# A change to a kernel

A Trainium2 kernel in raw Bass. Each change is traced through the code before it is run; then its result is given, and at the end why.

## The inputs

The reference program's inputs, by name, type and shape:

~~~text
x: float32 [32, 256, 128]
adj: float32 [32, 256, 256]
L0_gnn_w_se: float32 [3, 128]
L0_gnn_b_se: float32 [3]
L0_gnn_conv1_w: float32 [128, 128, 1]
L0_gnn_bn1_g: float32 [128]
L0_gnn_bn1_b: float32 [128]
L0_gnn_bn1_m: float32 [128]
L0_gnn_bn1_v: float32 [128]
L0_gnn_conv2_w: float32 [128, 128, 17]
L0_gnn_bn2_g: float32 [128]
L0_gnn_bn2_b: float32 [128]
L0_gnn_bn2_m: float32 [128]
L0_gnn_bn2_v: float32 [128]
L0_gnn_w_msg: float32 [128, 128]
L0_gnn_b_msg: float32 [128]
L0_gnn_w_ih: float32 [384, 256]
L0_gnn_b_ih: float32 [384]
L0_gnn_w_hh: float32 [384, 128]
L0_gnn_b_hh: float32 [384]
~~~

## The kernel

This version passes the check below. Parts that the changes do not touch are left out, as marked.

~~~python
from contextlib import ExitStack
import numpy as np
import concourse.bass as bass
from concourse import mybir
ALU = mybir.AluOpType
ACT = mybir.ActivationFunctionType
F32 = mybir.dt.float32
F32R = mybir.dt.float32r
P = 128
B = 32
N = 256
TAPS = 17
PAD = 8
EPS = 1e-5
GB = 8
NG = B // GB
C = GB * N
PH = 4
# ... lines 19 to 21 left out
CH = 512
NC = C // CH
MB = N // P
NB = CH // P
TG = TAPS // 4
SL = GB * J
QS = SL // NC
KIND = 16
Q = GB // 4
MW = P + 4
# ... lines 32 to 43 left out
IDN = 15
NCST = IDN + P
ISD1, ISD2, SC1, SC2, SH1, SH2, TM1, TM2, BR, BZ, BH, NSC2 = range(12)
NVEC = 12
W1, HHR, HHZ, HHN, ICR, ICZ, ICN, IMR, IMZ, IMN = range(10)
# ... lines 49 to 52 left out
def build(nc, xt_d, xn_d, adj_d, wsm_d, wm_d, wcv_d, cst_d, bmsg_d, out_d):
    with ExitStack() as ctx:
        def sb(name, shape, dt=F32):
            return ctx.enter_context(nc.sbuf_tensor(name, shape, dt))
        def sem(name):
            return ctx.enter_context(nc.semaphore(name))
        x = sb("x", [P, C])
        xs = sb("xs", [P, 2, CH])
        x_hi, x_lo = sb("x_hi", [P, C], F32R), sb("x_lo", [P, C], F32R)
        xn = sb("xn", [P, C // P, P])
        adj = sb("adj", [P, 2, 2, MB, N])
        H = sb("H", [P, PH, SL])
        EF = sb("EF", [P, 2, 10, QS])
        V_hi, V_lo = sb("V_hi", [P, NS, SL], F32R), sb("V_lo", [P, NS, SL], F32R)
        cw_hi = sb("cw_hi", [P, TAPS + NSUM * TG, P], F32R)
        cw_lo = sb("cw_lo", [P, TAPS + NSUM * TG, P], F32R)
        w_hl = sb("w_hl", [P, 2, NW, P], F32R)
        w_hi, w_lo = w_hl[:, 0], w_hl[:, 1]
        wm = sb("wm", [P, MW])
        cst = sb("cst", [P, NCST])
        vec = sb("vec", [P, NVEC])
        bmsg_r = sb("bmsg_r", [P, MW], F32R)
        ones_r = sb("ones_r", [P, P], F32R)
        S = sb("S", [P, Q, MB, 4, 4])
        sq3, sq, sqn = sb("sq3", [P, MB * 4, 3]), sb("sq", [P, MB * 4, 1]), sb("sqn", [P, MB * 4, 1])
        U = sb("U", [P, 2, MB, 4, 32], F32R)
        LR = sb("LR", [P, 2, N], F32R)
        msg = sb("msg", [P, GB, MB, P])
        m_hi, m_lo = sb("m_hi", [P, C], F32R), sb("m_lo", [P, C], F32R)
        c_hi, c_lo = sb("c_hi", [P, C], F32R), sb("c_lo", [P, C], F32R)
        r, z, hn = sb("r", [P, 2, CH]), sb("z", [P, 2, CH]), sb("hn", [P, 2, CH])
        A = [z[:, 0], r[:, 0], z[:, 1], r[:, 1]]
# ... lines 85 to 91 stand in the diff
        P1_later = ef[:, 2 * CH:4 * CH].rearrange("p (c n) -> p c n", c=2)
        S_later = [hn[:, 0, :]] + [ef[:, (j % 2) * CH:(j % 2 + 1) * CH] for j in (1, 2)]
        S_first = [x[:, CH:2 * CH], ef[:, SL:SL + CH], ef[:, 0:CH]]
        E_all = ef[:, 0:4 * SL].rearrange("p (c j) -> p c j", c=4)
        F_one = ef[:, 4 * SL:5 * SL]
        w_first = hn[:, 1, 0:SM]
        w_rest = adj[:, 1, :, :, :].rearrange("p b m n -> p (b m n)")[:, 0:(NW - NF) * P]
        taps = xn
        tapsum = [x[:, i * CH:(i + 1) * CH].rearrange("p (g o) -> p g o", g=TG) for i in range(4)]
        tapsum.append(hn[:, 0, :].rearrange("p (g o) -> p g o", g=TG))
        last_tap = z[:, 1, 0:P].rearrange("p (g o) -> p g o", g=1)
        bmsg = z[0:2, 1, P:P + MW]
        x_first = r
        bank = [ctx.enter_context(nc.psum_tensor(f"bank{i}", [P, CH], F32)) for i in range(8)]
        conv1_bank = bank[0]
        msg_bank = [bank[1], bank[7]]
        lr_bank = [bank[6], bank[1]]
        turn_bank = [bank[6], bank[6], bank[6], bank[0]]
        r_bank, z_bank, in_bank, hn_bank = bank[2], bank[3], bank[4], bank[5]
        dist_bank = bank[2:6]
        nmp_bank = [bank[1], bank[0]]
        conv2_bank = [bank[6], bank[7]]
        conv1_first_bank = [bank[0], bank[2], bank[3], bank[4]]
        lr_first_bank = [bank[5], bank[0]]
        x_loaded = [sem(f"x_loaded{k}") for k in range(NC)]
        x_first_loaded = [sem(f"x_first_loaded{s}") for s in range(2)]
        xs_loaded = [sem(f"xs_loaded{s}") for s in range(2)]
        xn_loaded = [sem(f"xn_loaded{k}") for k in range(NC)]
        adj_loaded = [sem(f"adj_loaded{s}") for s in range(2)]
        out_stored = [sem(f"out_stored{k}") for k in range(NC)]
# ... lines 122 to 144 left out
        gx_done, rhn_done, in_done, z_done = sem("gx_done"), sem("rhn_done"), sem("in_done"), sem("z_done")
        r_ready, hn_ready, z_ready, n_ready = sem("r_ready"), sem("hn_ready"), sem("z_ready"), sem("n_ready")
        gated_ready, narg_ready, diff_ready, f_ready = (
            sem("gated_ready"), sem("narg_ready"), sem("diff_ready"), sem("f_ready"))
        shift_ready, act_out_ready = sem("shift_ready"), sem("act_out_ready")
        turn_done, y_ready = sem("turn_done"), sem("y_ready")
        stats_ready, mv_ready, rstd_ready, out_ready = (
            sem("stats_ready"), sem("mv_ready"), sem("rstd_ready"), sem("out_ready"))
        block = ctx.enter_context(nc.Block())
        def chunk(t, k):
            return t[:, k * CH:(k + 1) * CH]
        def nodes(t, b, mb):
            return t[:, b * N + mb * P:b * N + (mb + 1) * P]
        def both_blocks(bank):
            return bank[:, 0:MB * MW].rearrange("p (m c) -> p m c", m=MB)
        def part(t, s, k):
            return t[:, s, k * QS:(k + 1) * QS]
# ... lines 162 to 172 left out
        def _(sp):
            def load_x(g, k):
                sp.dma_start(chunk(x, k), xt_d[g, :, k * CH:(k + 1) * CH]).then_inc(x_loaded[k], 16)
            def load_xs(g, k):
                sp.dma_start(xs[:, k % 2], xt_d[g, :, k * CH:(k + 1) * CH]).then_inc(xs_loaded[k % 2], 16)
            def load_xn(g, k):
                sp.dma_start(xn[:, NB * k:NB * k + NB, :],
# ... lines 180 to 194 stand in the diff
            sp.dma_start(w_first[:, 0:P], wsm_d[:, 0:P]).then_inc(small_loaded[0], 16)
            load_xs(0, 0)
            sp.dma_start(cst[:, 0:IDN], cst_d[:, 0:IDN]).then_inc(cst_loaded, 16)
            load_xs(0, 1)
            sp.dma_start(wm[:, :], wm_d[:, :]).then_inc(wm_loaded, 16)
            for k in (2, 3):
                sp.dma_start(x_first[:, k - 2], xt_d[0, :, k * CH:(k + 1) * CH]).then_inc(x_first_loaded[k - 2], 16)
            sp.dma_start(bmsg, bmsg_d[:, :]).then_inc(bias_loaded, 16)
            sp.dma_start(taps[:, :, :], wcv_d[:, 0:TAPS - 1, :]).then_inc(taps_loaded, 16)
            sp.dma_start(last_tap, wcv_d[:, TAPS - 1:TAPS, :]).then_inc(taps_loaded, 16)
            sp.dma_start(cst[:, IDN:], cst_d[:, IDN:]).then_inc(idn_loaded, 16)
            load_adj(0, 0)
            sp.dma_start(w_first[:, P:SM], wsm_d[:, P:SM]).then_inc(hhr_loaded, 16)
            sp.dma_start(w_rest, wsm_d[:, SM:]).then_inc(small_loaded[1], 16)
            sp.wait_ge(gatesw_ready, 1)
            load_adj(0, 1)
            load_adj_late(0, 2)
            sp.wait_ge(sum23_ready, 1)
            for k in range(NC):
                load_x(0, k)
            load_adj_late(0, 3)
            sp.wait_ge(cw_ready, NP - 1)
            for k in range(NC):
                load_xn(0, k)
            with sp.Fori(0, NG - 1) as g:
                sp.wait_ge(t_ready, 4)
                for s in range(2):
                    sp.wait_ge(msg_done, 8 * g + 2 * s + 6)
                    load_xs(g + 1, s)
                    sp.wait_ge(a_ready, 8 * g + 2 * s + 6)
                    load_adj(g + 1, s)
                for k in range(NC):
                    if k < 2:
                        sp.wait_ge(msg_done, 8 * g + 2 * k + 10)
                        load_xs(g + 1, k + 2)
                    sp.wait_ge(diff_ready, 4 * g + k + 1)
                    load_x(g + 1, k)
                for pair in range(2, 4):
                    load_adj_late(g + 1, pair)
                for k in range(NC):
                    store(g, k)
# ... lines 236 to 245 stand in the diff
                return nc.tensor.matmul(out, lhs, rhs, start=start, stop=stop, skip_group_check=True)
            def three(out, w_h, w_l, v_h, v_l, start, stop):
                mm(out, w_h, v_h, start=start)
                mm(out, w_h, v_l)
                return mm(out, w_l, v_h, stop=stop)
            def conv1(g, k, first=False):
# ... lines 252 to 255 left out
                three(out[:, :], w_hi[:, W1, :], w_lo[:, W1, :], chunk(x_hi, k), chunk(x_lo, k),
                      True, True).then_inc(conv1_done, 1)
            def messages(g, b, first=False):
# ... lines 259 to 261 left out
                src = x_first[:, k - 2] if first and k >= 2 else xs[:, k % 2]
                rows = bmsg_r[:, :].rearrange("p (o d) -> p o d", o=1).broadcast_to([P, MB, MW])
                mm(out, ones_r[:, :], rows, start=True)
                for mb in range(MB):
                    at = (b % 2) * N + mb * P
                    last = mm(out[:, mb], src[:, at:at + P], wm[:, :], stop=(mb == MB - 1))
                last.then_inc(msg_done, 1)
            def turn_rows(g, q, first=False):
                pe.wait_ge(rows_ready, 2 * g + q + 1)
                out = (lr_first_bank if first else lr_bank)[q]
                for i in range(2):
                    for mb in range(MB):
                        last = nc.tensor.transpose(out[:, i * N + mb * P:i * N + (mb + 1) * P],
                                                   f32(U[:, i, mb]).rearrange("p b k -> p (b k)"), cst[:, IDN:IDN + P])
                last.then_inc(lr_done, 1)
            def distances(g, q):
# ... lines 278 to 280 left out
                for mb in range(MB):
                    for i in range(4):
                        rows = slice(32 * i, 32 * i + KIND)
                        last = mm(dist_bank[i][:, mb * N:(mb + 1) * N], LR[rows, 0, mb * P:(mb + 1) * P],
                                  LR[rows, 1, :], start=True, stop=True)
                        if mb == MB - 1:
                            last.then_inc(dist_done, 1)
            def gather(g, b, first):
# ... lines 289 to 292 left out
                elif b == 2:
                    if first:
                        pe.wait_ge(lr_ready, 2)
                    else:
                        pe.wait_ge(y_ready, 4 * g)
# ... lines 298 to 303 left out
            def conv2(g, n, first):
# ... lines 305 to 317 left out
                if n == 0 and not first:
                    pe.wait_ge(y_ready, 4 * g - 1)
# ... lines 320 to 333 left out
            def mix_stage(g, first):
                for n in range(NP):
# ... lines 336 to 342 left out
                    elif n == 0:
                        turn(g - 1, NC - 1, False)
                        pe.wait_ge(z_ready, 4 * g)
                        pe.wait_ge(hn_ready, 4 * g)
                        pe.wait_ge(narg_ready, 4 * g)
# ... lines 348 to 356 left out
            def gates(g, k, last):
                xk, mk, ck = ((chunk(a, k), chunk(b, k)) for a, b in ((x_hi, x_lo), (m_hi, m_lo), (c_hi, c_lo)))
                def part(out, w, v, start=False, stop=False):
                    return three(out[:, :], w_hi[:, w, :], w_lo[:, w, :], v[0], v[1], start, stop)
                if k >= 1:
                    pe.wait_ge(r_ready, 4 * g + k)
                part(r_bank, HHR, xk, start=True)
                if k >= 1:
                    pe.wait_ge(hn_ready, 4 * g + k)
                part(hn_bank, HHN, xk, start=True, stop=True)
                if k >= 1:
                    pe.wait_ge(z_ready, 4 * g + k)
                part(z_bank, HHZ, xk, start=True).then_inc(gx_done, 1)
                if k == NC - 1 and not last:
                    pe.wait_ge(y_ready, 4 * g + 2)
                    turn_rows(g + 1, 0)
                if k == 0:
                    pe.wait_ge(m_ready, 4 * g + 4)
                part(r_bank, IMR, mk)
                if k >= 1:
                    part(r_bank, ICR, ck, stop=True).then_inc(rhn_done, 1)
                if k == NC - 1 and not last:
                    conv1(g + 1, k)
                part(z_bank, IMZ, mk)
                if k >= 1:
                    pe.wait_ge(narg_ready, 4 * g + k)
                part(in_bank, IMN, mk, start=True)
                if k < NC - 1 and not last:
                    conv1(g + 1, k)
                if k == 0:
                    pe.wait_ge(c_ready, 4 * g + 4)
                    part(r_bank, ICR, ck, stop=True).then_inc(rhn_done, 1)
                part(in_bank, ICN, ck, stop=True).then_inc(in_done, 1)
                part(z_bank, ICZ, ck, stop=True).then_inc(z_done, 1)
            def turn(g, k, last):
                pe.wait_ge(f_ready, 4 * g + k + 1)
                if k == 2 and not last:
                    pe.wait_ge(lr_ready, 2 * g + 3)
                elif k in (1, 2):
                    pe.wait_ge(y_ready, 4 * g + k)
                elif k == NC - 1 and not last:
                    pe.wait_ge(h_ready, 4 * g + 8)
                for j in range(NB):
# ... lines 400 to 415 stand in the diff
            pe.wait_ge(wm_loaded, 16)
            pe.wait_ge(small_ready, 2)
            for b in range(6):
                messages(0, b, True)
            mix_stage(0, True)
            pe.wait_ge(gatesw_ready, 1)
            with pe.Fori(0, NG - 1) as g:
                gru_stage(g, False)
                mix_stage(g + 1, False)
            gru_stage(NG - 1, True)
        @block.scalar
        def _(act):
            def v(c):
                return vec[:, c:c + 1]
            def split_x(g, k, first):
                if first and k >= 2:
                    act.wait_ge(x_first_loaded[k - 2], 16)
                    src = x_first[:, k - 2]
                else:
                    act.wait_ge(xs_loaded[k % 2], 32 * g + 16 * (k // 2) + (16 if first else 0))
                    src = xs[:, k % 2]
                if not first:
                    act.wait_ge(gx_done, 4 * g + k - 3)
                nc.scalar.activation(chunk(x_hi, k), src, ACT.Copy).then_inc(xhi_ready, 1)
            def relu1(g, k, first=False):
                act.wait_ge(conv1_done, 4 * g + k + 1)
                src = (conv1_first_bank[k] if first else conv1_bank)[:, :].rearrange("p (b c i) -> p b c i", b=2, c=PH)
                dst = H[:, :, :].rearrange("p c (b j) -> p b c j", b=GB)[:, 2 * k:2 * k + 2, :, JP:JP + NI]
                nc.scalar.activation(dst, src, ACT.Relu, bias=v(SH1), scale=v(SC1)).then_inc(h_ready, 1)
# ... lines 445 to 449 left out
            def operands(g, q, first=False):
# ... lines 451 to 453 left out
                src = (lr_first_bank if first else lr_bank)[q]
                nc.scalar.activation(LR[:, :, :], src[:, :].rearrange("p (i n) -> p i n", i=2),
# ... lines 456 to 461 left out
            def sums_hi(g, pair):
                act.wait_ge(nmp_done, 8 * g + 2 * pair + 2)
                nc.scalar.activation(chunk(m_hi, pair), nmp_bank[pair % 2][:, :], ACT.Copy).then_inc(mhi_ready, 1)
            def h3_hi(g, k):
                act.wait_ge(h_ready, 4 * g + k + 1)
                nc.scalar.activation(part(V_hi, H3, k), part(H, 3, k), ACT.Copy).then_inc(h3hi_ready, 1)
# ... lines 468 to 471 left out
            def slot_high(slot, src, n):
                act.wait_ge(slot_diff, n)
                nc.scalar.activation(V_hi[:, slot, :], src, ACT.Copy).then_inc(slot_hi, 1)
# ... lines 475 to 478 left out
            def shared(g, j, first):
# ... lines 480 to 484 left out
                src, dst = conv2_bank[(3 * j) % 2][:, :], (S_first if first else S_later)[j]
                nc.scalar.activation(dst, src, ACT.Identity,
                                     bias=(v(SH2) if j == 0 else 0.0), scale=v(SC2)).then_inc(s_ready, 1)
            def relu2(g, c):
                act.wait_ge(t_ready, 4 * g + c + 1)
                nc.scalar.activation(phase(c_hi, c), inner(c), ACT.Relu).then_inc(chi_ready, 1)
            def mix_stage(g, first):
# ... lines 492 to 525 left out
                    slot_high(F3, F_one, 5)
                relu2(g, 0)
                weights(g, 6)
                shared(g, 2, first)
                relu2(g, 1)
                weights(g, 7)
                sums_hi(g, 2)
# ... lines 533 to 546 stand in the diff
                            operands(g + 1, 0)
                    act.wait_ge(rhn_done, 4 * g + k + 1)
                    nc.scalar.activation(r[:, k % 2, :], r_bank[:, :], ACT.Tanh, bias=v(BR), scale=0.5).then_inc(r_ready, 1)
                    nc.scalar.activation(hn[:, k % 2, :], hn_bank[:, :], ACT.Identity, bias=v(BH),
                                         scale=0.5).then_inc(hn_ready, 1)
                    if not last and k in (1, 2):
                        late_hi(g + 1, k - 1)
# ... lines 554 to 561 stand in the diff
                    if not last:
# ... lines 563 to 570 stand in the diff
                split_x(0, k, True)
                if k == 2:
                    act.wait_ge(bn1_ready, 1)
                    relu1(0, 0, True)
            sums = cw_hi[:, TAPS:, :].rearrange("p (s g) o -> p s g o", g=TG)
            def sum_hi(s):
# ... lines 577 to 579 left out
            def gates_hi():
                act.wait_ge(hhr_loaded, 16)
                nc.scalar.activation(w_hi[:, 1:NF, :], w_first[:, P:SM].rearrange("p (a b) -> p a b", b=P), ACT.Copy)
                act.wait_ge(small_loaded[1], 16)
                nc.scalar.activation(w_hi[:, NF:, :], w_rest.rearrange("p (a b) -> p a b", b=P),
# ... lines 585 to 613 left out
            with act.Fori(0, NG - 1) as g:
                gru_stage(g, False)
                mix_stage(g + 1, False)
            gru_stage(NG - 1, True)
        @block.gpsimd
        def _(pool):
            def rsqrt(dst, src, eps, n):
                shape = [P, dst.shape[1]]
                nc.gpsimd.tensor_tensor(dst, src, eps.broadcast_to(shape), ALU.add).then_inc(eps_added, 1)
                pool.wait_ge(eps_added, n)
                return nc.gpsimd.tensor_tensor(dst, dst, pconst[:, 2:3].broadcast_to(shape), ALU.pow)
# ... lines 625 to 627 left out
            def step(dst, a, b, op):
                nc.gpsimd.tensor_tensor(dst, a, b, op).then_inc(pool_step, 1)
                steps[0] += 1
                pool.wait_ge(pool_step, steps[0])
            for c, value in enumerate((EPS, 4.0 * EPS, -0.5, 0.5, -1.0)):
                nc.gpsimd.memset(pconst[:, c:c + 1], value).then_inc(pconst_ready, 1)
            pool.wait_ge(pconst_ready, 5)
            pool.wait_ge(cst_loaded, 16)
            rsqrt(pair(vec, ISD1), pair(cst, V1), pconst[:, 0:1], 1).then_inc(eps_added, 1)
            pool.wait_ge(eps_added, 2)
            step(pair(vec, SC1), pair(vec, ISD1), pair(cst, G1), ALU.mult)
            step(pair(vec, TM1), pair(vec, SC1), pair(cst, M1), ALU.mult)
            nc.gpsimd.tensor_tensor(pair(vec, SH1), pair(cst, B1), pair(vec, TM1), ALU.subtract).then_inc(bn1_ready, 1)
            pool.wait_ge(bn1_ready, 1)
            half_c = pconst[:, 3:4]
            step(pair(vec, TM1), pair(cst, BIR), pair(cst, BHR), ALU.add)
            step(pair(vec, BR), pair(vec, TM1), half_c.broadcast_to([P, 2]), ALU.mult)
            nc.gpsimd.tensor_tensor(vec[:, BH:BH + 1], cst[:, BHN:BHN + 1], half_c, ALU.mult).then_inc(vec_ready, 1)
            pool.wait_ge(taps_loaded, 32)
            t = taps[:, :, :].rearrange("p (g k) o -> p g k o", k=4)
            for i, a, b in ((1, 0, 2), (2, 1, 3)):
                nc.gpsimd.tensor_tensor(tapsum[i], t[:, :, a, :], t[:, :, b, :], ALU.add).then_inc(pool_sums_ready, 1)
            def chunk_rstd(g, k):
                pool.wait_ge(mv_ready, 4 * g + k + 1)
                rsqrt(rstd[:, NB * k:NB * k + NB], mv[:, NB * k:NB * k + NB, 1], pconst[:, 1:2],
                      4 * g + k + 3).then_inc(rstd_ready, 1)
            with pool.Fori(0, NG - 1) as g:
                for k in range(NC):
# ... lines 656 to 667 stand in the diff
            def step(ins):
                steps[0] += 1
                ins.then_inc(setup_step, 1)
                dve.wait_ge(setup_step, steps[0])
            def v(c):
                return vec[:, c:c + 1]
            def con(c, n=P):
                return cst[0:n, c:c + 1]
            TT, TS, STT = nc.vector.tensor_tensor, nc.vector.tensor_scalar, nc.vector.scalar_tensor_tensor
            def setup_small():
                rows = H[:, :, :].rearrange("p c (b j) -> p (c b) j", b=GB)
                nc.vector.memset(rows[:, :, 0:JP], 0.0)
                nc.vector.memset(rows[:, :, JP + NI:J], 0.0)
                nc.vector.memset(f32(U[:, :, :, :, :]), 0.0)
                nc.vector.memset(f32(ones_r[:, :]), 0.0)
                step(nc.vector.memset(f32(bmsg_r[:, :]), 0.0))
                nc.vector.memset(f32(ones_r[0:2, :]), 1.0)
                nc.vector.memset(f32(U[:, 0, :, :, SQH + 2:SQL + 3]), 1.0)
                step(nc.vector.memset(f32(U[:, 1, :, :, SQH:SQL + 1]), 1.0))
                dve.wait_ge(whi_ready, 1)
                TT(w_lo[:, 0, :], w_first[:, 0:P], f32(w_hi[:, 0, :]), ALU.subtract).then_inc(small_ready, 1)
            def setup_messages():
                dve.wait_ge(bias_loaded, 16)
                step(nc.vector.tensor_copy(bmsg_r[0:2, :], bmsg))
                dve.wait_ge(cst_loaded, 16)
                STT(bmsg_r[0:2, :], f32(bmsg_r[0:2, :]), con(KNM, 2), bmsg, ALU.mult,
                    ALU.add).then_inc(small_ready, 1)
            def setup_bias():
                dve.wait_ge(vec_ready, 1)
                step(TS(v(NSC2), v(SC2), -1.0, None, ALU.mult))
            def setup_sum(i, a, b):
                t = taps[:, :, :].rearrange("p (g k) o -> p g k o", k=4)
                return TT(tapsum[i], t[:, :, a, :], t[:, :, b, :], ALU.add)
            def setup_gates_lo():
                dve.wait_ge(whi_ready, 2)
                TT(w_lo[:, 1:NF, :], w_first[:, P:SM].rearrange("p (a b) -> p a b", b=P), f32(w_hi[:, 1:NF, :]),
                   ALU.subtract)
                TT(w_lo[:, NF:, :], w_rest.rearrange("p (a b) -> p a b", b=P), f32(w_hi[:, NF:, :]),
                   ALU.subtract).then_inc(gatesw_ready, 1)
            lo_sums, hi_sums = (c[:, TAPS:, :].rearrange("p (s g) o -> p s g o", g=TG) for c in (cw_lo, cw_hi))
            def setup_sum_lo(s, n):
                dve.wait_ge(cwhi_ready, n)
                return TT(lo_sums[:, s], tapsum[s], f32(hi_sums[:, s]), ALU.subtract)
            def setup_last_tap_lo(n):
                dve.wait_ge(cwhi_ready, n)
                return TT(cw_lo[:, TAPS - 1:TAPS, :], last_tap, f32(cw_hi[:, TAPS - 1:TAPS, :]),
                          ALU.subtract)
            def setup_taps_lo(f, n):
                dve.wait_ge(cwhi_ready, n)
                dst, src, hi = (t[:, 0:TAPS - 1, :].rearrange("p (g k) o -> p g k o", k=4)[:, :, f]
                                for t in (cw_lo, taps, cw_hi))
                return TT(dst, src, f32(hi), ALU.subtract)
            def split_x(g, k, first):
                dve.wait_ge(xhi_ready, 4 * g + k + 1)
                src = x_first[:, k - 2] if first and k >= 2 else xs[:, k % 2]
                TT(chunk(x_lo, k), src, f32(chunk(x_hi, k)), ALU.subtract).then_inc(x_ready, 1)
            def shifted(a, n, q):
                flat = H[:, :, :].rearrange("p a b -> p (a b)")
                at = a * SL + q * QS + 1
                return flat[:, at:at + n * SL].rearrange("p (a b) -> p a b", a=n)[:, :, 0:QS]
            def early_differences(g, k):
                dve.wait_ge(h_ready, 4 * g + k + 1)
                TT(EF[:, k % 2, 8, :], part(H, 2, k), part(H, 3, k), ALU.subtract)
                TT(EF[:, k % 2, 9, :], part(H, 3, k), shifted(0, 1, k)[:, 0], ALU.subtract).then_inc(d_ready, 1)
            def h3_lo(g, k):
                dve.wait_ge(h3hi_ready, 4 * g + k + 1)
                TT(part(V_lo, H3, k), part(H, 3, k), f32(part(V_hi, H3, k)), ALU.subtract).then_inc(h3_ready, 1)
            def d_lo(g, k):
                cols = slice(k * QS, (k + 1) * QS)
                dve.wait_ge(vahi_ready, 4 * g + k + 1)
                TT(V_lo[:, D2:D3 + 1, cols], EF[:, k % 2, 8:10, :], f32(V_hi[:, D2:D3 + 1, cols]),
                   ALU.subtract).then_inc(va_ready, 1)
            def slots_e_low():
                TT(E_all[:, 0:2], H[:, 0:2, :], H[:, 2:4, :], ALU.subtract)
            def slots_e_high():
                flat = H[:, :, :].rearrange("p a b -> p (a b)")
                TT(E_all[:, 2:4], H[:, 2:4, :], flat[:, 1:2 * SL + 1].rearrange("p (a b) -> p a b", a=2),
                   ALU.subtract).then_inc(slot_diff, 1)
            def slot_f(c, used):
                dve.wait_ge(slot_lo if used else slot_diff, used or 1)
                nxt = E_all[:, c + 1] if c < 3 else ef[:, 1:SL + 1]
                TT(F_one, E_all[:, c], nxt, ALU.subtract).then_inc(slot_diff, 1)
            def slot_low(slot, src, n):
                dve.wait_ge(slot_hi, n)
                TT(V_lo[:, slot, :], src, f32(V_hi[:, slot, :]), ALU.subtract).then_inc(slot_lo, 1)
            def late_differences_e(g, k):
                cols = slice(k * QS, (k + 1) * QS)
                TT(EF[:, k % 2, 0:2, :], H[:, 0:2, cols], H[:, 2:4, cols], ALU.subtract)
                TT(EF[:, k % 2, 2:4, :], H[:, 2:4, cols], shifted(0, 2, k), ALU.subtract).then_inc(e_ready, 1)
            def late_differences_f(g, k):
# ... lines 758 to 760 left out
                TT(EF[:, k % 2, 4:7, :], EF[:, k % 2, 0:3, :], EF[:, k % 2, 1:4, :], ALU.subtract).then_inc(ef_ready, 1)
            def late_lo(g, k):
# ... lines 763 to 765 left out
                TT(V_lo[:, E1:E3 + 1, cols], odd_e(k), f32(V_hi[:, E1:E3 + 1, cols]),
                   ALU.subtract).then_inc(vb_ready, 1)
            def rows(g, q, first=False):
                dve.wait_ge(msg_ready, 8 * g + 4 * q + 4)
                if not first or q == 1:
                    dve.wait_ge(lr_done, 2 * g + q)
                s = S[:, q].rearrange("p m b c -> p (m b) c")[:, :, 0:3]
                s2 = s.rearrange("p e (o c) -> p e o c", o=1).broadcast_to([P, MB * 4, 2, 3])
                left, right = (U[:, i].rearrange("p m b k -> p (m b) k") for i in range(2))
                hi, lo = (left[:, :, c:c + 6].rearrange("p e (o c) -> p e o c", o=2) for c in (0, 6))
                twice = right[:, :, 0:12].rearrange("p e (o h c) -> p e o h c", o=2, h=2)
                at = 6 * g + 3 * q
                nc.vector.tensor_copy(hi, s2)
                TT(sq3[:, :, :], s, s, ALU.mult).then_inc(rows_step, 1)
                dve.wait_ge(rows_step, at + 1)
                TT(lo, s2, f32(hi), ALU.subtract)
                TS(twice[:, :, :, 0, :], f32(hi), 2.0, None, ALU.mult)
                TT(sq[:, :, :], sq3[:, :, 0:1], sq3[:, :, 1:2], ALU.add).then_inc(rows_step, 1)
                dve.wait_ge(rows_step, at + 2)
                TS(twice[:, :, :, 1, :], f32(lo), 2.0, None, ALU.mult)
                for dst in (sqn[:, :, :], left[:, :, SQH:SQH + 1], right[:, :, SQH + 2:SQH + 3]):
                    last = STT(dst, sq[:, :, :], -1.0, sq3[:, :, 2:3], ALU.mult, ALU.subtract)
                last.then_inc(rows_step, 1)
                dve.wait_ge(rows_step, at + 3)
                TT(left[:, :, SQL:SQL + 1], sqn[:, :, :], f32(left[:, :, SQH:SQH + 1]), ALU.subtract)
                TT(right[:, :, SQL + 2:SQL + 3], sqn[:, :, :], f32(right[:, :, SQH + 2:SQH + 3]),
                   ALU.subtract).then_inc(rows_ready, 1)
            def mask(g, b):
# ... lines 794 to 796 left out
                TT(A[b % 4], A[b % 4], adj[:, b // 2 % 2, b % 2].rearrange("p m n -> p (m n)"),
                   ALU.mult).then_inc(a_ready, 1)
            def sums_lo(g, pair):
                dve.wait_ge(mhi_ready, 4 * g + pair + 1)
                TT(chunk(m_lo, pair), nmp_bank[pair % 2][:, :], f32(chunk(m_hi, pair)),
                   ALU.subtract).then_inc(m_ready, 1)
            def product(g, j, side, first):
# ... lines 804 to 810 left out
                src, shr = conv2_bank[n % 2][:, :], (S_first if first else S_later)[j]
                STT(dst, grid(src), v(NSC2 if side else SC2), grid(shr), ALU.mult, ALU.add).then_inc(prod_used, 1)
            def conv_sum(g, c, first):
# ... lines 814 to 816 left out
                if c < 2:
                    TT(t, p1, t, ALU.add).then_inc(t_step, 1)
                    dve.wait_ge(t_step, 4 * g + 2 * c + 1)
                    TT(t, t, phase(x, c), ALU.add).then_inc(t_ready, 1)
                    TT(p1, p1, phase(x, c + 2), ALU.add).then_inc(t_step, 1)
                else:
                    dve.wait_ge(t_step, 4 * g + 2 * (c - 2) + 2)
                    TT(t, p1, t, ALU.subtract).then_inc(t_ready, 1)
            def conv_lo(g, c):
                dve.wait_ge(chi_ready, 4 * g + c + 1)
                STT(phase(c_lo, c), inner(c), 0.0, f32(phase(c_hi, c)), ALU.max, ALU.subtract).then_inc(c_ready, 1)
            def node_rows(k):
                return xn[:, NB * k:NB * k + NB, :]
            def residual(g, k):
                dve.wait_ge(turn_done, 4 * g + k + 1)
                dve.wait_ge(xn_loaded[k], 16 * g + 16)
                STT(node_rows(k), node_rows(k), 4.0, turn_bank[k][:, :].rearrange("p (a d) -> p a d", a=NB), ALU.mult,
                    ALU.add).then_inc(y_ready, 1)
            def norm_stats(g, k):
                dve.wait_ge(y_ready, 4 * g + k + 1)
                for j in range(NB):
                    last = nc.vector.bn_stats(stats[:, NB * k + j, :], node_rows(k)[:, j, :])
                last.then_inc(stats_ready, 1)
            def norm_mean(k):
# ... lines 841 to 852 stand in the diff
                        what(*args)
                def stats_done(k):
                    norm(lambda: dve.wait_ge(stats_ready, 4 * prev + k + 1))
                first = prev is None
                def late_differences(k):
                    late_differences_e(g, k)
                    late_differences_f(g, k)
                rows(g, 1, first)
                if first:
                    dve.wait_ge(va_ready, NC)
# ... lines 863 to 868 left out
                else:
# ... lines 870 to 872 left out
                    residual(prev, NC - 1)
# ... lines 874 to 876 left out
                norm(norm_stats, prev, 0)
# ... lines 878 to 883 left out
                norm(norm_stats, prev, 1)
# ... lines 885 to 889 left out
                norm(norm_mean, 0)
                norm(norm_mean, 1)
# ... lines 892 to 895 left out
                norm(norm_stats, prev, 2)
                if first:
                    slot_f(2, 3)
                norm(norm_stats, prev, 3)
                stats_done(3)
                sums_lo(g, 0)
                norm(norm_mean, 2)
                norm(norm_mean, 3)
                norm(normalise, prev, 0)
                norm(normalise, prev, 1)
# ... lines 906 to 911 left out
                for k in range(NC):
                    dve.wait_ge(x_loaded[k], 16 * g + 16)
                conv_sum(g, 0, first)
                norm(normalise, prev, 2)
# ... lines 916 to 924 left out
                norm(normalise, prev, 3)
# ... lines 926 to 930 left out
                mask(g, 7)
                conv_sum(g, 2, first)
                conv_lo(g, 2)
                product(g, 2, 1, first)
                conv_sum(g, 3, first)
                sums_lo(g, 3)
# ... lines 937 to 943 stand in the diff
                        rows(g + 1, 0)
                    dve.wait_ge(r_ready, 4 * g + k + 1)
                    dve.wait_ge(hn_ready, 4 * g + k + 1)
                    STT(hk, rk, 1.0, hk, ALU.add, ALU.mult).then_inc(gated_ready, 1)
                    if not last and k in (1, 2):
                        late_lo(g + 1, k - 1)
                    if not last and k == NC - 1:
                        early_differences(g + 1, k)
                        h3_lo(g + 1, k)
                    dve.wait_ge(gated_ready, 4 * g + k + 1)
                    dve.wait_ge(in_done, 4 * g + k + 1)
                    TT(hk, hk, in_bank[:, :], ALU.add).then_inc(narg_ready, 1)
                    if k >= 1:
                        residual(g, k - 1)
                    if not last and k < NC - 1:
                        early_differences(g + 1, k)
                        h3_lo(g + 1, k)
                    dve.wait_ge(n_ready, 4 * g + k + 1)
                    TT(rk, chunk(x, k), hk, ALU.subtract).then_inc(diff_ready, 1)
                    if not last and k < 2:
                        late_differences_e(g + 1, k)
                    dve.wait_ge(diff_ready, 4 * g + k + 1)
                    dve.wait_ge(z_ready, 4 * g + k + 1)
                    STT(rk, zk, -1.0, rk, ALU.add, ALU.mult).then_inc(f_ready, 1)
# ... lines 968 to 991 stand in the diff
            early_differences(0, 0)
            h3_lo(0, 0)
            setup_messages()
            early_differences(0, 1)
            h3_lo(0, 1)
            d_lo(0, 0)
# ... lines 998 to 1003 left out
            step(setup_sum(3, 2, 3))
            TT(tapsum[4], tapsum[0], tapsum[3], ALU.add).then_inc(tapsum_ready, 1)
# ... lines 1006 to 1011 left out
            rows(0, 0, True)
# ... lines 1013 to 1017 left out
            with dve.Fori(0, NG - 1) as g:
                gru_stage(g, False)
                mix_stage(g + 1, g)
            gru_stage(NG - 1, True)
# ... lines 1022 to 1024 left out
    return negate, np.eye(P, dtype=np.float32)
def kernel(**inputs):
# ... lines 1027 to 1030 left out
    xp = x.reshape(B, NI, PH, P).transpose(0, 2, 1, 3).reshape(B, N, P)
    ap = adj.reshape(B, NI, PH, NI, PH).transpose(0, 2, 1, 4, 3).reshape(B, N, N)
# ... lines 1033 to 1061 left out
~~~

## The check

Each version is built for the chip and then run in the instruction-level simulator with its race detector on. The run must end, and the outputs must be finite and agree with the reference within bounds. A version can fail by a data race, a semaphore race, a deadlock, NaN or inf, wrong values, a read of memory that it has not written, or a refusal by the build. The simulator fills memory that was never written with NaN and refuses most reads of bytes that still belong to an earlier tile. The race detector takes semaphore waits and drains, with what follows from them, as order. Queue order serves between TensorE's matmuls and transposes, except in the row-tile case below; on another engine it does not order a compute instruction's write after an earlier compute instruction's read, whatever the distance. It also counts as data races, when nothing orders them, two engines on one PSUM bank and 32-partition quadrant, reads included; two matmuls from different row tiles of one tiling mode into one bank and quadrant; and two Pool instructions in which different Q7 cores both read or both write the same 16 partitions, the cores being counted from each operand's start partition. A wait on an engine's compute instruction covers its earlier compute instructions. Most reads of SBUF or PSUM bytes last written under another tensor's name are refused, padding included.

## Change 1, to the kernel above

~~~diff
--- before.py
+++ after.py
@@ -85,7 +85,7 @@
         stats = sb("stats", [P, C // P, 6])
         mv = sb("mv", [P, C // P, 2])
         rstd = sb("rstd", [P, C // P])
-        shift = sb("shift", [P, NB])
+        shift = sb("shift", [P, NC, NB])
         pconst = sb("pconst", [P, 5])
         ef = EF[:, :, :, :].rearrange("p u a b -> p (u a b)")
         P1_first = xs
@@ -180,15 +180,23 @@
                              xn_d[g, :, NB * k:NB * k + NB, :]).then_inc(xn_loaded[k], 16)
             def load_adj(g, pair):
                 sp.dma_start(adj[:, pair % 2], adj_d[g, pair]).then_inc(adj_loaded[pair % 2], 16)
-            def store(g, k, last=False):
-                if not last:
-                    sp.wait_ge(out_ready, 4 * g + k + 1)
-                elif k == 1:
-                    sp.wait_ge(act_out_ready, 1)
-                else:
-                    sp.wait_ge(out_ready, 4 * g + k + (1 if k == 0 else 0))
+            def store(g, k):
+                sp.wait_ge(out_ready, 4 * g + k + 1)
                 sp.dma_start(out_d[g, :, NB * k:NB * k + NB, :],
                              xn[:, NB * k:NB * k + NB, :]).then_inc(out_stored[k], 16)
+            def store_last(g):
+                def rows(a, b):
+                    return out_d[g, :, a:b, :], xn[:, a:b, :]
+                sp.wait_ge(out_ready, 4 * g + 1)
+                sp.dma_start(*rows(0, NB)).then_inc(out_stored[0], 16)
+                for k in (1, 2):
+                    sp.wait_ge(act_out_ready, k)
+                    sp.dma_start(*rows(NB * k, NB * k + NB)).then_inc(out_stored[k], 16)
+                k = NC - 1
+                sp.wait_ge(out_ready, 4 * g + 2)
+                sp.dma_start(*rows(NB * k, NB * k + 2)).then_inc(out_stored[k], 16)
+                sp.wait_ge(act_out_ready, 3)
+                sp.dma_start(*rows(NB * k + 2, NB * k + NB)).then_inc(out_stored[k], 16)
             def load_adj_late(g, pair):
                 sp.wait_ge(a_ready, 8 * g + 2 * pair - 2)
                 load_adj(g, pair)
@@ -236,10 +244,9 @@
                 for k in range(NC):
                     sp.wait_ge(out_stored[k], 16 * g + 16)
                     load_xn(g + 1, k)
+            store_last(NG - 1)
             for k in range(NC):
-                store(NG - 1, k, True)
-            for k in range(NC):
-                sp.wait_ge(out_stored[k], 16 * NG)
+                sp.wait_ge(out_stored[k], 16 * NG + (16 if k == NC - 1 else 0))
         @block.tensor
         def _(pe):
             def mm(out, lhs, rhs, start=False, stop=False):
@@ -400,16 +407,45 @@
                     turned = nc.tensor.transpose(turn_bank[k][:, j * P:(j + 1) * P],
                                                  r[:, k % 2, j * P:(j + 1) * P], cst[:, IDN:IDN + P])
                 turned.then_inc(turn_done, 1)
+            def gates_final(g):
+                k = NC - 1
+                xk, mk, ck = ((chunk(a, k), chunk(b, k)) for a, b in ((x_hi, x_lo), (m_hi, m_lo), (c_hi, c_lo)))
+                def part(out, w, v, start=False, stop=False):
+                    return three(out[:, :], w_hi[:, w, :], w_lo[:, w, :], v[0], v[1], start, stop)
+                pe.wait_ge(r_ready, 4 * g + k)
+                part(r_bank, HHR, xk, start=True)
+                part(r_bank, IMR, mk)
+                pe.wait_ge(hn_ready, 4 * g + k)
+                part(hn_bank, HHN, xk, start=True, stop=True)
+                part(r_bank, ICR, ck, stop=True).then_inc(rhn_done, 1)
+                turn(g, k - 1, True)
+                pe.wait_ge(narg_ready, 4 * g + k)
+                part(in_bank, IMN, mk, start=True)
+                part(in_bank, ICN, ck, stop=True).then_inc(in_done, 1)
+                pe.wait_ge(z_ready, 4 * g + k)
+                part(z_bank, HHZ, xk, start=True)
+                part(z_bank, IMZ, mk)
+                part(z_bank, ICZ, ck, stop=True).then_inc(z_done, 1)
+            def turn_final(g):
+                k = NC - 1
+                for h in range(2):
+                    pe.wait_ge(f_ready, 4 * g + k + 1 + h)
+                    for j in range(2 * h, 2 * h + 2):
+                        turned = nc.tensor.transpose(turn_bank[k][:, j * P:(j + 1) * P],
+                                                     r[:, k % 2, j * P:(j + 1) * P], cst[:, IDN:IDN + P])
+                    turned.then_inc(turn_done, 1)
             def gru_stage(g, last):
                 for k in range(NC):
-                    gates(g, k, last)
-                    if k >= 1:
-                        turn(g, k - 1, last)
+                    if last and k == NC - 1:
+                        gates_final(g)
+                        turn_final(g)
+                    else:
+                        gates(g, k, last)
+                        if k >= 1:
+                            turn(g, k - 1, last)
                     if not last:
                         messages(g + 1, 2 * k)
                         messages(g + 1, 2 * k + 1)
-                if last:
-                    turn(g, NC - 1, last)
             pe.wait_ge(small_ready, 1)
             for k in range(NC):
                 conv1(0, k, True)
@@ -533,14 +569,16 @@
                 relu2(g, 2)
                 sums_hi(g, 3)
                 relu2(g, 3)
-            def normalise_one(k):
-                act.wait_ge(shift_ready, 1)
-                for j in range(NB * k, NB * k + NB):
-                    last = nc.scalar.activation(xn[:, j, :], xn[:, j, :], ACT.Identity, bias=shift[:, j - NB * k:j - NB * k + 1],
-                                                scale=rstd[:, j:j + 1])
+            def normalise(g, k, js=range(NB)):
+                act.wait_ge(shift_ready, k)
+                for j in js:
+                    n = NB * k + j
+                    last = nc.scalar.activation(xn[:, n, :], xn[:, n, :], ACT.Identity, bias=shift[:, k, j:j + 1],
+                                                scale=rstd[:, n:n + 1])
                 last.then_inc(act_out_ready, 1)
             def gru_stage(g, last):
                 for k in range(NC):
+                    final = last and k == NC - 1
                     if not last:
                         split_x(g + 1, k, False)
                         if k == NC - 1:
@@ -554,8 +592,10 @@
                     if not last:
                         relu1(g + 1, k)
                         h3_hi(g + 1, k)
-                    act.wait_ge(z_done, 4 * g + k + 1)
-                    nc.scalar.activation(z[:, k % 2, :], z_bank[:, :], ACT.Tanh, bias=v(BZ), scale=0.5).then_inc(z_ready, 1)
+                    if not final:
+                        act.wait_ge(z_done, 4 * g + k + 1)
+                        nc.scalar.activation(z[:, k % 2, :], z_bank[:, :], ACT.Tanh, bias=v(BZ),
+                                             scale=0.5).then_inc(z_ready, 1)
                     act.wait_ge(narg_ready, 4 * g + k + 1)
                     nc.scalar.activation(hn[:, k % 2, :], hn[:, k % 2, :], ACT.Tanh,
                                          bias=cst[:, BIN:BIN + 1]).then_inc(n_ready, 1)
@@ -563,8 +603,15 @@
                         message(g + 1, 2 * k)
                         d_hi(g + 1, k)
                         message(g + 1, 2 * k + 1)
-                if last:
-                    normalise_one(1)
+                    if final:
+                        act.wait_ge(z_done, 4 * g + k + 1)
+                        for h in range(2):
+                            half = slice(h * N, (h + 1) * N)
+                            nc.scalar.activation(z[:, k % 2, half], z_bank[:, half], ACT.Tanh, bias=v(BZ),
+                                                 scale=0.5).then_inc(z_ready, 1)
+                        normalise(g, 1)
+                        normalise(g, 2)
+                        normalise(g, 3, (2, 3))
             act.wait_ge(small_loaded[0], 16)
             nc.scalar.activation(w_hi[:, 0, :], w_first[:, 0:P], ACT.Copy).then_inc(whi_ready, 1)
             for k in range(NC):
@@ -656,12 +703,6 @@
                     chunk_rstd(g, k)
             for k in range(NC):
                 chunk_rstd(NG - 1, k)
-                if k == 1:
-                    pool.wait_ge(rstd_ready, 4 * (NG - 1) + k + 1)
-                    part = slice(NB * k, NB * k + NB)
-                    step(shift[:, :], mv[:, part, 0], rstd[:, part], ALU.mult)
-                    nc.gpsimd.tensor_tensor(shift[:, :], shift[:, :], pconst[:, 4:5].broadcast_to([P, NB]),
-                                            ALU.mult).then_inc(shift_ready, 1)
         @block.vector
         def _(dve):
             steps = [0]
@@ -841,12 +882,54 @@
                 for j in range(NB * k, NB * k + NB):
                     last = nc.vector.bn_aggr(mv[:, j, :], stats[:, j, :])
                 last.then_inc(mv_ready, 1)
-            def normalise(g, k):
+            def normalise(g, k, js=range(NB)):
                 dve.wait_ge(rstd_ready, 4 * g + k + 1)
-                for j in range(NB):
+                for j in js:
                     y, n = node_rows(k)[:, j, :], NB * k + j
                     last = TS(y, y, mv[:, n, 0:1], rstd[:, n:n + 1], ALU.subtract, ALU.mult)
                 last.then_inc(out_ready, 1)
+            def norm_shift(g, k):
+                at = slice(NB * k, NB * k + NB)
+                dve.wait_ge(rstd_ready, 4 * g + k + 1)
+                STT(shift[:, k, :], mv[:, at, 0], -1.0, rstd[:, at], ALU.mult, ALU.mult).then_inc(shift_ready, 1)
+            def final_chunk(g):
+                k = NC - 1
+                rk, zk, hk = r[:, k % 2, :], z[:, k % 2, :], hn[:, k % 2, :]
+                residual(g, k - 1)
+                dve.wait_ge(r_ready, 4 * g + k + 1)
+                dve.wait_ge(hn_ready, 4 * g + k + 1)
+                STT(hk, rk, 1.0, hk, ALU.add, ALU.mult).then_inc(gated_ready, 1)
+                dve.wait_ge(gated_ready, 4 * g + k + 1)
+                dve.wait_ge(in_done, 4 * g + k + 1)
+                TT(hk, hk, in_bank[:, :], ALU.add).then_inc(narg_ready, 1)
+                norm_shift(g, k - 2)
+                norm_stats(g, k - 1)
+                dve.wait_ge(n_ready, 4 * g + k + 1)
+                TT(rk, chunk(x, k), hk, ALU.subtract).then_inc(diff_ready, 1)
+                dve.wait_ge(stats_ready, 4 * g + k)
+                norm_mean(k - 1)
+                dve.wait_ge(diff_ready, 4 * g + k + 1)
+                for h in range(2):
+                    half = slice(h * N, (h + 1) * N)
+                    dve.wait_ge(z_ready, 4 * g + k + 1 + h)
+                    STT(rk[:, half], zk[:, half], -1.0, rk[:, half], ALU.add, ALU.mult).then_inc(f_ready, 1)
+                for h in range(2):
+                    rows = xn[:, NB * k + 2 * h:NB * k + 2 * h + 2, :]
+                    dve.wait_ge(turn_done, 4 * g + k + 1 + h)
+                    if h == 0:
+                        dve.wait_ge(xn_loaded[k], 16 * g + 16)
+                    src = turn_bank[k][:, h * N:(h + 1) * N].rearrange("p (a d) -> p a d", a=2)
+                    STT(rows, rows, 4.0, src, ALU.mult, ALU.add).then_inc(y_ready, 1)
+                norm_shift(g, k - 1)
+                for h in range(2):
+                    dve.wait_ge(y_ready, 4 * g + k + 1 + h)
+                    for j in range(2 * h, 2 * h + 2):
+                        last = nc.vector.bn_stats(stats[:, NB * k + j, :], node_rows(k)[:, j, :])
+                last.then_inc(stats_ready, 1)
+                dve.wait_ge(stats_ready, 4 * g + k + 1)
+                norm_mean(k)
+                norm_shift(g, k)
+                normalise(g, k, (0, 1))
             def mix_stage(g, prev):
                 def norm(what, *args):
                     if prev is not None:
@@ -937,7 +1020,12 @@
                 conv_lo(g, 3)
             def gru_stage(g, last):
                 for k in range(NC):
+                    if last and k == NC - 1:
+                        final_chunk(g)
+                        continue
                     rk, zk, hk = r[:, k % 2, :], z[:, k % 2, :], hn[:, k % 2, :]
+                    if last and k == 2:
+                        normalise(g, 0)
                     if not last and k == 0:
                         split_x(g + 1, 0, False)
                     if not last and k == 2:
@@ -968,24 +1056,13 @@
                     if last and k >= 1:
                         norm_stats(g, k - 1)
                         dve.wait_ge(stats_ready, 4 * g + k)
-                        if k < NC - 1:
-                            norm_mean(k - 1)
-                        if k == 2:
-                            normalise(g, 0)
+                        norm_mean(k - 1)
                     if not last:
                         if k < 2:
                             late_differences_f(g + 1, k)
                         if k < NC - 1:
                             split_x(g + 1, k + 1, False)
                         d_lo(g + 1, k)
-                if last:
-                    residual(g, NC - 1)
-                    norm_mean(NC - 2)
-                    norm_stats(g, NC - 1)
-                    dve.wait_ge(stats_ready, 4 * g + NC)
-                    norm_mean(NC - 1)
-                    for k in range(2, NC):
-                        normalise(g, k)
             setup_small()
             for k in range(NC):
                 split_x(0, k, True)
~~~

### Trace

1. The diff hunk by hunk.
 - `shift` grows from `[P, NB]` to `[P, NC, NB]`, 48 more bytes per partition.
 - SP: `store` loses its last form. `store_last` issues five stores from `xn`, using `out_ready`, `act_out_ready` and `out_stored`; the closing waits add 16 for k = 3.
 - PE: `gates_final` and `turn_final` handle the last chunk of the last group. They touch `r_bank`, `hn_bank`, `in_bank`, `z_bank`, `turn_bank[3]`, and `f_ready`, `turn_done`.
 - ACT: `normalise` replaces `normalise_one`; the last `z` tanh moves later and is split in halves.
 - Pool: the shift computation goes.
 - DVE: `normalise` takes `js`; `norm_shift` and `final_chunk` are new; the old tail is removed and `normalise(g, 0)` moves to the start of k = 2.

2. Constants: GB = 8, N = 256, so C = 2048, CH = 512, NC = 4, NB = 4, NG = 4, and the last g is 3. The last group's counters start at 4g = 12.

3. Do the store counts match? DVE calls `normalise(3, 0)`, giving `out_ready` 13, and `normalise(3, 3, (0, 1))`, giving 14. SP waits `4 * g + 1` = 13 and `4 * g + 2` = 14. ACT produces `act_out_ready` 1, 2, 3 for chunk 1, chunk 2 and rows 2 and 3 of chunk 3; SP waits 1, 2, 3 in that order. `out_stored[3]` takes 16 in each of groups 0 to 2 and 32 in the last, so 80 = 16 * 4 + 16. Two DMAs share that semaphore, but only their full total is waited for, and a full total means that all of the data has landed.

4. Does the last `gates_final` hang? PE waits `r_ready` 15 and `hn_ready` 15, both from ACT's k = 2 work, then increments `rhn_done` to 16. Next is `turn(3, 2, True)`, waiting `f_ready` 15 and, by `elif k in (1, 2)`, `y_ready` 14. DVE made `f_ready` 15 at k = 2, and `residual(g, 1)` in that trip made `y_ready` 14. DVE's `final_chunk` opens with `residual(g, 2)`, which waits `turn_done` 15, supplied by that turn. `narg_ready` 15 and `z_ready` 15 also come from k = 2. `in_done` 16 then frees DVE for `narg_ready` 16, ACT for `n_ready` 16, and PE's `z_done` 16 frees ACT. No cycle appears.

5. `gates_final` drops the `gx_done` increment. Its printed waiter is `act.wait_ge(gx_done, 4 * g + k - 3)` in `split_x`, with g at most 3: the highest value is 12, reached by the end of group 2. That closes. The operands `mk` and `ck` were already covered by the `m_ready` and `c_ready` waits at k = 0 of the same group.

6. Are accumulation groups in order? `r_bank` opens with HHR `start=True`, then IMR, then ICR; the HHN group sits in `hn_bank`, another bank. The turn writes `turn_bank[2]`, bank 6. `in_bank` and `z_bank` each open with their own start. No two groups share a bank.

7. The split `z` tanh. ACT waits `z_done` 16, which closes PE's writing of `z_bank`; its two halves then read the bank with no other user. They write `z[:, 1, 0:256]` and `z[:, 1, 256:512]`, giving `z_ready` 16 and 17. DVE waits `4 * g + k + 1 + h` = 16 and 17. DVE's earlier reading of `z[:, 1]` at k = 1 preceded `f_ready` 14, on which PE's turn for k = 1 waited before `z_done` 16. That is ordered.

8. The norm chain. `norm_shift(g, 1)` waits `rstd_ready` 14, which Pool gives after `mv_ready` 14. `norm_shift(g, 2)` comes after `norm_mean(2)` and waits `rstd_ready` 15; `norm_shift(g, 3)` waits 16. `shift_ready` reaches 1, 2, 3, and ACT waits k = 1, 2, 3. `shift[:, k, :]` is written as `[P, 4]` from `mv[:, at, 0]` and `rstd[:, at]`, all SBUF. The product −1·mean·rstd is the bias that `scale * in + bias` needs. Pool's removed `step` was its last use in the printed loop, and `pconst[:, 4:5]` is still initialised though unused here.

9. Same-engine writes after reads on DVE. The subtraction that overwrites `rk` follows `gated_ready` 16, which covers the earlier read. In-place normalising of chunk 3 rows 0 and 1 follows `stats_ready` 16 and `rstd_ready` 16, so `bn_stats` has ended. ACT's rows 2 and 3 are behind `shift_ready` 3, itself after those waits. Nothing is open.

10. Now the halves of the last turn. PE runs, for h = 0: wait `f_ready` 16, transposes j = 0, 1 into `turn_bank[3][:, 0:256]`, `turn_done` 16. For h = 1: wait `f_ready` 17, transposes j = 2, 3 into `turn_bank[3][:, 256:512]`, `turn_done` 17. `turn_bank = [bank[6], bank[6], bank[6], bank[0]]`, so both halves lie in `bank[0]`, a `[P, 512]` fp32 tensor: one 2 KiB bank, all four quadrants.

11. DVE's side: both gating STTs are issued first, giving `f_ready` 16 and 17. Then for h = 0 it runs `dve.wait_ge(turn_done, 4 * g + k + 1 + h)` = 16, an `xn_loaded[3]` wait, and an STT reading `turn_bank[k][:, 0:256]`. Only for h = 1 does it wait for 17.

12. Does anything hold PE's second pair away from DVE's first read? PE's second pair waits only `f_ready` 17, which DVE raised before its residual read, so that gives no order after the read. DVE's read waits `turn_done` 16, raised by the transpose j = 1, before the second pair. The `xn_loaded[3]` wait is a DMA completion and involves no PE work. Hence the transposes j = 2, 3 and the read of columns 0 to 255 are unordered either way.

13. The columns are disjoint, but the Trainium skill's PSUM page says that a collision goes by bank and 32-partition quadrant, and a TensorE write against a VectorE read at other columns still collides. Here both span all 128 partitions. The unsplit turn raised one `turn_done` after all four transposes, so the exposure is new. The check counts such a pair as a data race.

14. Is `bank[0]` otherwise free? Its group 3 readers, among them `sums_lo` for pair 3, end before `m_ready` 16, which PE awaited at k = 0; `conv1` is not issued in the last group. The sole conflict there is the one in step 12.

15. Weighing: counts, deadlock, shapes and values close in the printed lines. The fault is the half-chunk `residual` read of `bank[0]` beside PE's second pair of transposes, which no wait orders on any schedule, so the race detector should report it. The forecast is a data race on a PSUM bank.

Verdict before the run: it fails with a data race (chance of passing: 4 in 100).

### Result

The version failed with a data race.

~~~text
PsumBankConflict: PSUM bank conflict (core 0): DVE READ(bank0) and the earlier PE WRITE(bank0) both use PSUM bank 0, partitions 0-31, and nothing orders them: the earlier instruction is PE instruction #1280 and engine DVE is only synchronized with PE instructions through #1278.
Prior Instruction I-1090 :  PE Matmult out=[dt.float32@bank0_set+384:[[512, 128], [1, 128]]] in=[dt.float32@cst_set+15:[[143, 128], [1, 128]], dt.float32@r_set+896:[[1024, 128], [1, 128]]] start_tensor_calc=True stop_tensor_calc=True is_transpose=True tile_size=(128, 128) tile_position=(0, 0)  update:S[turn_done]++1
Current Instruction I-2282 : DVE TensorScalarPtr wait:S[xn_loaded3]>=64 out=[dt.float32@xn_set+1536:[[2048, 128], [1, 256]]] in=[dt.float32@xn_set+1536:[[2048, 128], [1, 256]], 4, dt.float32@bank0_set:[[512, 128], [1, 256]]] op0=AluOpType.mult reverse0=False op1=AluOpType.add reverse1=False apply_transpose=False is_tensor_scalar_addr=False is_scalar_tensor_tensor=True is_tensor_tensor_scan=False negate_second_output=False  update:S[y_ready]++1
~~~

## Trying a fix

Step 12 found it. The prior instruction at `bank0_set+384` is the j = 3 transpose; the current one is the h = 0 residual, reading 256 columns of bank 0 after `xn_loaded3` 64. DVE is synchronized through PE #1278, while the transpose is #1280.

~~~diff
--- before.py
+++ after.py
@@ -108,4 +108,5 @@
         lr_bank = [bank[6], bank[1]]
         turn_bank = [bank[6], bank[6], bank[6], bank[0]]
+        final_turn_bank = [bank[0], bank[1]]
         r_bank, z_bank, in_bank, hn_bank = bank[2], bank[3], bank[4], bank[5]
         dist_bank = bank[2:6]
@@ -432,5 +433,5 @@
                     pe.wait_ge(f_ready, 4 * g + k + 1 + h)
                     for j in range(2 * h, 2 * h + 2):
-                        turned = nc.tensor.transpose(turn_bank[k][:, j * P:(j + 1) * P],
+                        turned = nc.tensor.transpose(final_turn_bank[h][:, j * P:(j + 1) * P],
                                                      r[:, k % 2, j * P:(j + 1) * P], cst[:, IDN:IDN + P])
                     turned.then_inc(turn_done, 1)
@@ -919,5 +920,5 @@
                     if h == 0:
                         dve.wait_ge(xn_loaded[k], 16 * g + 16)
-                    src = turn_bank[k][:, h * N:(h + 1) * N].rearrange("p (a d) -> p a d", a=2)
+                    src = final_turn_bank[h][:, h * N:(h + 1) * N].rearrange("p (a d) -> p a d", a=2)
                     STT(rows, rows, 4.0, src, ALU.mult, ALU.add).then_inc(y_ready, 1)
                 norm_shift(g, k - 1)
~~~

The second half moves to `bank[1]`, so DVE can read `bank[0]` beside it, and the split stays. The risk is an earlier user of `bank[1]`: its last printed readers, `sums_hi` and `sums_lo` for pair 2, precede `m_ready` 16, which PE awaits at k = 0, and the last group issues no messages or `turn_rows`. Counts and columns are unchanged. Left-out lines or a hidden second fault remain the smaller risk. Chance of passing: 90 in 100.

The patched version passed the check.

The run confirms in the simulator that moving the second pair to `bank[1]` removes the conflict; it was not run on a chip. The patch cures the fault, adds no wait, and gives up no overlap. The forecast's "the last group issues no messages or `turn_rows`" holds for its `gru_stage` only: `rows(g, 1, first)` in `mix_stage` implies a `turn_rows` for q = 1, likely in left-out lines, into `lr_bank[1]`, also `bank[1]`. In the simulator, the pass shows that no use of `bank[1]` in those lines conflicts with the moved half.

## Why change 1 failed

The deciding rule, given by the message and by the Trainium skill's PSUM page, goes by bank and 32-partition quadrant, not by column. Before the change, `turn` raised `turn_done` once, after all four transposes, so no write of that turn remained when DVE read its bank. A chip is exposed too: that page says such an overlap raises `PSUM_COLLISION` and the read mostly returns wrong data. Whether the two overlap in time in this kernel was not tried on a chip.

The trace in hindsight. The forecast was right, and by the real cause; steps 10 to 13 decided it. Steps 5 and 14 rest partly on left-out lines, such as those of `mix_stage`, where another wait on `gx_done` or another use of `bank[0]` could stand. The message bears out step 12: the wait of the h = 0 read covers PE only through #1278, and #1280 is the j = 3 transpose. The closings of steps 3 to 9 are not shown by this failure alone; the pass of the patched version, which keeps those lines, supports them in the simulator.

To carry over. When a PSUM result is split so that a VectorE read of one part starts while TensorE still writes another, check that the parts lie in different banks or quadrants, or that a wait orders the read against the remaining writes; disjoint columns are not enough.
